# End-of-tile output path reworked: transposed residual and mask streamed through small rings, final transposes removed

A Trainium2 kernel in raw Bass, reviewed for correctness before it was run.

## The reference

~~~python
import numpy as np
import jax
import jax.numpy as jnp
def _softmax(x, axis=-1):
    return jax.nn.softmax(x, axis=axis)
def _gelu(x):
    return jax.nn.gelu(x, approximate=True)
def _silu(x):
    return jax.nn.silu(x)
def _sigmoid(x):
    return jax.nn.sigmoid(x)
def _layernorm(x, axis=-1, eps=1e-05):
    m = jnp.mean(x, axis=axis, keepdims=True)
    v = jnp.var(x, axis=axis, keepdims=True)
    return (x - m) / jnp.sqrt(v + eps)
def _scatter_add(tgt, idx, src, axis=0):
    return tgt.at[idx].add(src)
def _segment_sum(src, seg, n):
    return jax.ops.segment_sum(src, seg, n)
kernel_name = 'mk_adj_preln_d1_adj_r2_c4dc38'
def setup_inputs(seed: int=0):
    np.random.seed(seed)
    _w = jnp.asarray
    def _rec_inputs():
        import jax
        import jax.numpy as jnp
        _gk = jax.random.key(seed)
        x = 7.22e-05 + 1 * jax.random.normal(jax.random.fold_in(_gk, 1), (64, 128, 128), jnp.float32)
        _w = (1.0 + jnp.arange(128, dtype=jnp.float32)) ** (-0.5)
        _w = _w / _w.mean()
        _pij = jnp.clip(0.0625 * _w[:, None] * _w[None, :], 0.0, 1.0)
        _a = jax.random.uniform(jax.random.fold_in(_gk, 2), (64, 128, 128)) < _pij
        _af = _a.astype(jnp.float32)
        adj = _af
        _nm = jnp.ones((64, 128), dtype=bool)
        nodemask = jnp.where(_nm, 1.0, 0.0).astype(jnp.float32)
        return (x, adj, nodemask)
    x, adj, nodemask = _rec_inputs()
    def _L0_gnn_setup():
        import jax, jax.numpy as jnp
        import numpy as np
        B, N, D, C, L = (64, 256, 128, 128, 5)
        EDGE_P = 0.02
        def _gru_cell(m, h, w_ih, w_hh, b_ih, b_hh):
            gi = m @ w_ih.T + b_ih
            gh = h @ w_hh.T + b_hh
            i_r, i_z, i_n = jnp.split(gi, 3, axis=-1)
            h_r, h_z, h_n = jnp.split(gh, 3, axis=-1)
            r = jax.nn.sigmoid(i_r + h_r)
            z = jax.nn.sigmoid(i_z + h_z)
            n = jnp.tanh(i_n + r * h_n)
            return (1.0 - z) * n + z * h
        key = jax.random.key(seed)
        ks = jax.random.split(key, 8)
        x = jax.random.normal(ks[0], (B, N, D), dtype=jnp.float32)
        adj = (jax.random.uniform(ks[1], (B, N, N)) < EDGE_P).astype(jnp.float32)
        mask = jnp.ones((B, N), dtype=jnp.float32)
        s = 1.0 / np.sqrt(C).astype(np.float32)
        weight = jax.random.uniform(ks[2], (L, C, C), minval=-s, maxval=s, dtype=jnp.float32)
        w_ih = jax.random.uniform(ks[3], (3 * C, C), minval=-s, maxval=s, dtype=jnp.float32)
        w_hh = jax.random.uniform(ks[4], (3 * C, C), minval=-s, maxval=s, dtype=jnp.float32)
        b_ih = jax.random.uniform(ks[5], (3 * C,), minval=-s, maxval=s, dtype=jnp.float32)
        b_hh = jax.random.uniform(ks[6], (3 * C,), minval=-s, maxval=s, dtype=jnp.float32)
        return dict(x=x, adj=adj, mask=mask, weight=weight, w_ih=w_ih, w_hh=w_hh, b_ih=b_ih, b_hh=b_hh)
    _L0_gnn_all = _L0_gnn_setup()
    _L0_gnn_in = {k: v for k, v in _L0_gnn_all.items() if k in ('weight', 'w_ih', 'w_hh', 'b_ih', 'b_hh')}
    del _L0_gnn_all
    return {'x': x, 'adj': adj, 'nodemask': nodemask, 'L0_gnn_weight': _L0_gnn_in['weight'], 'L0_gnn_w_ih': _L0_gnn_in['w_ih'], 'L0_gnn_w_hh': _L0_gnn_in['w_hh'], 'L0_gnn_b_ih': _L0_gnn_in['b_ih'], 'L0_gnn_b_hh': _L0_gnn_in['b_hh']}
def reference(x, adj, nodemask, L0_gnn_weight, L0_gnn_w_ih, L0_gnn_w_hh, L0_gnn_b_ih, L0_gnn_b_hh):
    import jax
    import jax.numpy as jnp
    def _L0_gnn_ref(x, adj, mask, weight, w_ih, w_hh, b_ih, b_hh):
        import jax, jax.numpy as jnp
        import numpy as np
        B, N, D, C, L = (64, 256, 128, 128, 5)
        EDGE_P = 0.02
        def _gru_cell(m, h, w_ih, w_hh, b_ih, b_hh):
            gi = m @ w_ih.T + b_ih
            gh = h @ w_hh.T + b_hh
            i_r, i_z, i_n = jnp.split(gi, 3, axis=-1)
            h_r, h_z, h_n = jnp.split(gh, 3, axis=-1)
            r = jax.nn.sigmoid(i_r + h_r)
            z = jax.nn.sigmoid(i_z + h_z)
            n = jnp.tanh(i_n + r * h_n)
            return (1.0 - z) * n + z * h
        A = (adj != 0).astype(x.dtype)
        h = x
        for l in range(weight.shape[0]):
            m = jnp.einsum('bnd,de->bne', h, weight[l])
            agg = jnp.einsum('bij,bid->bjd', A, m)
            h = _gru_cell(agg, h, w_ih, w_hh, b_ih, b_hh)
        return h * mask[..., None]
    h = jnp.maximum(_layernorm(x, axis=-1), 0.0)
    x = x + _L0_gnn_ref(h, adj, nodemask, L0_gnn_weight, L0_gnn_w_ih, L0_gnn_w_hh, L0_gnn_b_ih, L0_gnn_b_hh)
    return x
_drawn_inputs = setup_inputs
def setup_inputs(seed=0):
    import zlib
    import numpy as np
    out = dict(_drawn_inputs(seed))
    spreads = {}
    factors = {}
    for name, (base, spread) in spreads.items():
        noise = np.random.default_rng([zlib.crc32(name.encode()), seed]).standard_normal(out[name].shape)
        drawn = base * np.exp(spread * noise) if base else spread * noise
        out[name] = jnp.asarray(drawn.astype(out[name].dtype))
    for name, factor in factors.items():
        out[name] = (out[name] * factor).astype(out[name].dtype)
    return out
~~~

## The kernel before

This version passed the check below.

~~~python
from contextlib import ExitStack
import concourse.bass as bass
from concourse import mybir
ALU = mybir.AluOpType
ACT = mybir.ActivationFunctionType
AX = mybir.AxisListType
F32 = mybir.dt.float32
F16 = mybir.dt.float16
I32 = mybir.dt.int32
P = 128
TG = 4
TILE = TG * P
GATES = 3
CG = GATES * P
EPS = 1e-05
GROUPS = (4, 6, 6)
RING = 10
ADJ = 4
LN = 3
XSEM = 8
DIRECT = 1
STAGES = 9
EXPONENT = 0x7F800000
TOP = 2.0 ** 14
def gnn_kernel(nc, x, adj, maskT, fold_lhs, w_ihT, w_hhT, bias_ih, bias_hh, ident, out):
    B = x.shape[0]
    L = fold_lhs.shape[1]
    TILES = B // TG
    LAST = L - 1
    FIRST = GROUPS[0]
    starts = [sum(GROUPS[:g]) for g in range(len(GROUPS))]
    units = [(t, l) for t0, size in zip(starts, GROUPS) for l in range(L) for t in range(t0, t0 + size)]
    N = len(units)
    at = {u: K for K, u in enumerate(units)}
    inner = [sum(l < LAST for _, l in units[:K + 1]) for K in range(N)]
    prep = {}
    for t in reversed(range(FIRST, TILES)):
        gap = 3 if t < starts[1] + GROUPS[1] else 4
        prep[t] = min(at[t, 0] - STAGES, prep[t + 1] - gap if t + 1 < TILES else N)
    ends = {}
    for t in range(TILES):
        soon = min(at[t, LAST] + 2, N - 1) if t < TILES - 1 else N
        ends[t] = soon if t >= starts[-1] else max(soon, ends[t - 1] + 3 if t else 0)
    tile_at_stage = [{prep[t] + s: t for t in prep} for s in range(STAGES)]
    ending = {K: [t for t in ends if ends[t] == K] for K in range(N + 1)}
    x_t = x.rearrange("(t g) n d -> t n g d", g=TG)
    adj_t = adj.rearrange("(t g) i j -> t i g j", g=TG)
    out_t = out.rearrange("(t g) n d -> t n g d", g=TG)
    with ExitStack() as ctx:
        def sb(name, shape, dt=F32):
            return ctx.enter_context(nc.sbuf_tensor(name, shape, dt))
        def bank(name):
            return ctx.enter_context(nc.psum_tensor(name, [P, TILE], F32))
        def sem(name):
            return ctx.enter_context(nc.semaphore(name))
        x_all = sb("x_all", [P, TILES, TILE])
        adj_in = sb("adj_in", [P, ADJ, TILE])
        mask_sb = sb("mask_sb", [P, B])
        ident_sb = sb("ident_sb", [P, P])
        ones = sb("ones", [P, P])
        blank = sb("blank", [P, TILE], F16)
        fold_in = sb("fold_in", [P, L * P])
        wih_sb = sb("wih_sb", [P, CG])
        whh_sb = sb("whh_sb", [P, CG])
        table_warm = sb("table_warm", [P, 1])
        u_hi = sb("u_hi", [P, CG], F16)
        u_lo = sb("u_lo", [P, CG], F16)
        v_hi = sb("v_hi", [P, L, CG], F16)
        v_lo = sb("v_lo", [P, L, CG], F16)
        b_ih = sb("b_ih", [P, GATES])
        b_hh = sb("b_hh", [P, GATES])
        b_sum = sb("b_sum", [P, GATES])
        b_hn = sb("b_hn", [P, 1])
        w_max = sb("w_max", [P, 3])
        w_bound = sb("w_bound", [P, 2])
        top = sb("top", [P, 1])
        power = sb("power", [P, 1], I32)
        unscale = sb("unscale", [P, 1])
        scale = sb("scale", [P, 1])
        bn = sb("bn", [P, 2, TG, 6])
        mean_var = sb("mean_var", [P, 2, TG, 2])
        var_eps = sb("var_eps", [P, 2, TG])
        eps = sb("eps", [P, TG])
        neg_half = sb("neg_half", [P, TG])
        rstd = sb("rstd", [P, 2, TG])
        shift = sb("shift", [P, 2, TG])
        h0 = sb("h0", [P, LN, TILE])
        a = sb("a", [P, RING, TILE], F16)
        h = sb("h", [P, RING, TILE])
        hp = ctx.enter_context(nc.sbuf_tensor("hp", [P, RING, 2 * TG, P], F16))
        nat = ctx.enter_context(nc.sbuf_tensor("nat", [P, RING, 2 * TG, P], F16))
        s_hi = sb("s_hi", [P, 2, TILE], F16)
        s_lo = sb("s_lo", [P, 2, TILE], F16)
        r = sb("r", [P, TILE])
        z = sb("z", [P, 2, TILE])
        rhn = sb("rhn", [P, TILE])
        zh = sb("zh", [P, 2, TILE])
        ps_r, ps_z, ps_hn = bank("ps_r"), bank("ps_z"), bank("ps_hn")
        ps_in = (bank("ps_in0"), bank("ps_in1"))
        ps_s, ps_t, ps_f = bank("ps_s"), bank("ps_t"), bank("ps_f")
        x_loaded = [sem(f"x_loaded{i}") for i in range(XSEM)]
        adj_loaded = [sem(f"adj_loaded{i}") for i in range(ADJ)]
        nat_loaded = [sem(f"nat_loaded{i}") for i in range(RING)]
        hp_loaded = [sem(f"hp_loaded{i}") for i in range(RING)]
        stored = sem("stored")
        whh_loaded, wih_loaded, fold_loaded = sem("whh_loaded"), sem("wih_loaded"), sem("fold_loaded")
        bias_loaded, mask_loaded, ident_loaded = sem("bias_loaded"), sem("mask_loaded"), sem("ident_loaded")
        blank_set = sem("blank_set")
        consts_set, w_max_done, bound_mm, top_done = sem("consts_set"), sem("w_max_done"), sem("bound_mm"), sem("top_done")
        w_bound_done, power_done, unscale_done, scale_done = sem("w_bound_done"), sem("power_done"), sem("unscale_done"), sem("scale_done")
        bias_done, u_hi_done, u_lo_done = sem("bias_done"), sem("u_hi_done"), sem("u_lo_done")
        v_mm, v_hi_done, v_lo_done = sem("v_mm"), sem("v_hi_done"), sem("v_lo_done")
        bn_done, aggr_done, var_done, rstd_done = sem("bn_done"), sem("aggr_done"), sem("var_done"), sem("rstd_done")
        shift_done, h0_done, a_done, t_mm = sem("shift_done"), sem("h0_done"), sem("a_done"), sem("t_mm")
        nat_hi_init, nat_lo_init = sem("nat_hi_init"), sem("nat_lo_init")
        h_hi_init, h_lo_init, h_init = sem("h_hi_init"), sem("h_lo_init"), sem("h_init")
        s_mm, r_mm, z_mm, in_mm, f_mm = sem("s_mm"), sem("r_mm"), sem("z_mm"), sem("in_mm"), sem("f_mm")
        s_hi_done, s_lo_done = sem("s_hi_done"), sem("s_lo_done")
        r_done, z_done, n_done = sem("r_done"), sem("z_done"), sem("n_done")
        rhn_done, npre_done, zn_done, h_done = sem("rhn_done"), sem("npre_done"), sem("zn_done"), sem("h_done")
        zh_done, out_done = sem("zh_done"), sem("out_done")
        h_hi_done, h_lo_done = sem("h_hi_done"), sem("h_lo_done")
        def ps_end(t):
            return ps_t if t >= starts[-1] and t % 2 else ps_f
        def block_of(tile_ap, q):
            return tile_ap[:, q * P:(q + 1) * P]
        def h_hi(t):
            return hp[:, t % RING, 0:TG].rearrange("p g c -> p (g c)")
        def h_lo(t):
            return hp[:, t % RING, TG:2 * TG].rearrange("p g c -> p (g c)")
        def nat_hi(t):
            return nat[:, t % RING, 0:TG].rearrange("p g c -> p (g c)")
        def nat_lo(t):
            return nat[:, t % RING, TG:2 * TG].rearrange("p g c -> p (g c)")
        def pair(buffer, t):
            return buffer[:, t % RING].rearrange("p g c -> p (g c)")
        def folding(K):
            return (K + 2) // FIRST if K % FIRST == FIRST - 2 and K < LAST * FIRST else 0
        block = ctx.enter_context(nc.Block())
        @block.sync
        def _(sp):
            def load_x(t):
                if t >= XSEM:
                    sp.wait_ge(x_loaded[t % XSEM], 16 * (t // XSEM))
                sp.dma_start(x_all[:, t].rearrange("p (g d) -> p g d", g=TG), x_t[t]).then_inc(x_loaded[t % XSEM], 16)
            def load_adj(t):
                if t >= ADJ:
                    sp.wait_ge(a_done, t - ADJ + 1)
                sp.dma_start(adj_in[:, t % ADJ].rearrange("p (g d) -> p g d", g=TG), adj_t[t]).then_inc(
                    adj_loaded[t % ADJ], 16)
            def transpose_first(t):
                sp.wait_ge(nat_lo_init, t + 1)
                if t >= RING:
                    sp.wait_ge(r_mm, at[t - RING, LAST] + 1)
                sp.dma_start_transpose(hp[:, t % RING], pair(nat, t)).then_inc(hp_loaded[t % RING], 16)
            def transpose(K):
                t = units[K][0]
                sp.wait_ge(h_lo_done, inner[K])
                sp.dma_start_transpose(nat[:, t % RING], pair(hp, t)).then_inc(nat_loaded[t % RING], 16)
            def store(t):
                sp.wait_ge(out_done, t + 1)
                sp.dma_start(out_t[t], x_all[:, t].rearrange("p (g d) -> p g d", g=TG)).then_inc(stored, 16)
            load_x(0)
            sp.dma_start(fold_in[:].rearrange("p (l d) -> p l d", l=L), fold_lhs).then_inc(fold_loaded, 16)
            load_x(1)
            for t in range(2, FIRST):
                load_adj(t - 2)
                load_x(t)
            for t in range(FIRST - 2, FIRST):
                load_adj(t)
            for t in range(FIRST, XSEM):
                load_x(t)
            for t in range(DIRECT, FIRST):
                transpose_first(t)
            for K in range(1, N + 3):
                if K - 1 < N and units[K - 1][1] < LAST:
                    transpose(K - 1)
                if K in tile_at_stage[0]:
                    load_adj(tile_at_stage[0][K])
                    if tile_at_stage[0][K] + FIRST < TILES:
                        load_x(tile_at_stage[0][K] + FIRST)
                if K in tile_at_stage[6]:
                    transpose_first(tile_at_stage[6][K])
                for t in ending.get(K - 1, ()):
                    store(t)
            sp.wait_ge(stored, 16 * TILES)
        @block.tensor
        def _(pe):
            def three(ps, w_hi, w_lo, m_hi, m_lo, start, stop):
                nc.tensor.matmul(ps[:], w_hi, m_hi, start=start, stop=False)
                nc.tensor.matmul(ps[:], w_hi, m_lo, start=False, stop=False)
                return nc.tensor.matmul(ps[:], w_lo, m_hi, start=False, stop=stop)
            def h_product(K, k, ps):
                t = units[K][0]
                three(ps, block_of(u_hi, k), block_of(u_lo, k), h_hi(t), h_lo(t), True, k == 2)
            def h_products(K):
                t, l = units[K]
                if l == 0 and t < DIRECT:
                    pe.wait_ge(h_lo_init, t + 1)
                elif l == 0:
                    pe.wait_ge(hp_loaded[t % RING], 16 * (t // RING + (t % RING >= DIRECT)))
                else:
                    pe.wait_ge(h_lo_done, inner[at[t, l - 1]])
                if K:
                    pe.wait_ge(r_done, K)
                h_product(K, 0, ps_r)
                if K:
                    pe.wait_ge(z_done, K)
                h_product(K, 1, ps_z)
                if K:
                    pe.wait_ge(rhn_done, K)
                h_product(K, 2, ps_hn)
            def s_product(K, k, ps):
                t, l = units[K]
                return three(ps, block_of(v_hi[:, l], k), block_of(v_lo[:, l], k),
                             s_hi[:, K % 2], s_lo[:, K % 2], k == 2, True)
            def aggregate(K):
                t, l = units[K]
                if l == 0:
                    pe.wait_ge(nat_lo_init, t + 1)
                    pe.wait_ge(a_done, t + 1)
                else:
                    pe.wait_ge(nat_loaded[t % RING], 16 * (t // RING * LAST + l))
                if K:
                    pe.wait_ge(s_lo_done, K)
                for q in range(TG):
                    a_q = block_of(a[:, t % RING], q)
                    nc.tensor.matmul(block_of(ps_s, q), block_of(nat_hi(t), q), a_q, start=True, stop=False)
                    last = nc.tensor.matmul(block_of(ps_s, q), block_of(nat_lo(t), q), a_q, start=False, stop=True)
                last.then_inc(s_mm, 1)
            def transpose_first(t):
                pe.wait_ge(h0_done, 2 * t + 2)
                if t:
                    pe.wait_ge(h_init, t)
                for q in range(TG):
                    last = nc.tensor.transpose(block_of(ps_t, q), block_of(h0[:, t % LN], q), ident_sb[:])
                last.then_inc(t_mm, 1)
            def transpose_last(t):
                pe.wait_ge(h_done, at[t, LAST] + 1)
                if t > starts[-1]:
                    pe.wait_ge(out_done, t - 1)
                elif t:
                    pe.wait_ge(out_done, t)
                for q in range(TG):
                    last = nc.tensor.transpose(block_of(ps_end(t), q), block_of(h[:, t % RING], q), ident_sb[:])
                last.then_inc(f_mm, 1)
            def fold(l):
                if l:
                    pe.wait_ge(v_lo_done, l)
                nc.tensor.matmul(ps_f[:, 0:CG], block_of(fold_in, l), wih_sb[:], start=True, stop=True).then_inc(v_mm, 1)
            def awake(count):
                for _ in range(count):
                    nc.tensor.matmul(ps_in[0][:], block_of(blank, 0), blank[:], start=True, stop=True)
            def first():
                pe.wait_ge(blank_set, 1)
                awake(18)
                pe.wait_ge(consts_set, 3)
                pe.wait_ge(w_bound_done, 1)
                nc.tensor.matmul(ps_s[:, 0:2], ones[:], w_bound[:], start=True, stop=True).then_inc(bound_mm, 1)
                pe.wait_ge(ident_loaded, 16)
                transpose_first(0)
                fold(0)
                awake(8)
                pe.wait_ge(top_done, 1)
                pe.wait_ge(u_lo_done, 1)
            first()
            for K in range(N):
                h_products(K)
                if K == 0:
                    aggregate(0)
                    transpose_first(1)
                pe.wait_ge(s_lo_done, K + 1)
                if K < L * FIRST and K % FIRST == 0:
                    pe.wait_ge(v_lo_done, units[K][1] + 1)
                s_product(K, 0, ps_r).then_inc(r_mm, 1)
                s_product(K, 1, ps_z).then_inc(z_mm, 1)
                if 2 <= K + 1 < FIRST:
                    transpose_first(K + 1)
                if K in tile_at_stage[5]:
                    transpose_first(tile_at_stage[5][K])
                if K + 1 < N:
                    for t in ending[K]:
                        transpose_last(t)
                    aggregate(K + 1)
                if K >= 2:
                    pe.wait_ge(h_done, K - 1)
                s_product(K, 2, ps_in[K % 2]).then_inc(in_mm, 1)
                if folding(K):
                    fold(folding(K))
            for K in (N - 1, N):
                for t in ending[K]:
                    transpose_last(t)
        @block.scalar
        def _(act):
            def layernorm(t, half):
                act.wait_ge(shift_done, t + 1)
                if t >= LN:
                    act.wait_ge(nat_lo_init, t - LN + 1)
                    act.wait_ge(t_mm, t - LN + 1)
                for q in (2 * half, 2 * half + 1):
                    last = nc.scalar.activation(block_of(h0[:, t % LN], q), block_of(x_all[:, t], q), ACT.Relu,
                                                bias=shift[:, t % 2, q:q + 1], scale=rstd[:, t % 2, q:q + 1])
                last.then_inc(h0_done, 1)
            def natural_high(t):
                act.wait_ge(h0_done, 2 * t + 2)
                if t >= RING:
                    act.wait_ge(s_mm, at[t - RING, LAST] + 1)
                nc.scalar.activation(nat_hi(t), h0[:, t % LN], ACT.Relu).then_inc(nat_hi_init, 1)
            def transposed_high(t):
                act.wait_ge(t_mm, t + 1)
                nc.scalar.activation(h_hi(t), ps_t[:], ACT.Relu).then_inc(h_hi_init, 1)
            def transposed(t):
                act.wait_ge(t_mm, t + 1)
                if t < DIRECT:
                    act.wait_ge(h_lo_init, t + 1)
                if t >= RING:
                    act.wait_ge(f_mm, t - RING + 1)
                nc.scalar.activation(h[:, t % RING], ps_t[:], ACT.Relu).then_inc(h_init, 1)
            def s_high(K):
                act.wait_ge(s_mm, K + 1)
                nc.scalar.copy(s_hi[:, K % 2], ps_s[:]).then_inc(s_hi_done, 1)
            def gate_r(K):
                act.wait_ge(r_mm, K + 1)
                if K:
                    act.wait_ge(rhn_done, K)
                nc.scalar.activation(r[:], ps_r[:], ACT.Sigmoid, bias=b_sum[:, 0:1], scale=unscale[:, 0:1]).then_inc(r_done, 1)
            def gate_z(K):
                act.wait_ge(z_mm, K + 1)
                if K >= 2:
                    act.wait_ge(h_done, K - 1)
                nc.scalar.activation(z[:, K % 2], ps_z[:], ACT.Sigmoid, bias=b_sum[:, 1:2], scale=unscale[:, 0:1]).then_inc(z_done, 1)
            def gate_n(K):
                act.wait_ge(npre_done, K + 1)
                nc.scalar.activation(ps_in[K % 2][:], ps_in[K % 2][:], ACT.Tanh, bias=b_ih[:, 2:3],
                                     scale=unscale[:, 0:1]).then_inc(n_done, 1)
            def state_high(K):
                act.wait_ge(h_done, K + 1)
                t = units[K][0]
                nc.scalar.copy(h_hi(t), h[:, t % RING]).then_inc(h_hi_done, 1)
            def v_high(l):
                act.wait_ge(v_mm, l + 1)
                nc.scalar.activation(v_hi[:, l], ps_f[:, 0:CG], ACT.Copy, scale=scale[:, 0:1]).then_inc(v_hi_done, 1)
            def first():
                act.dma_start(whh_sb[:], w_hhT).then_inc(whh_loaded, 16)
                act.dma_start(wih_sb[:], w_ihT).then_inc(wih_loaded, 16)
                act.wait_ge(consts_set, 2)
                nc.scalar.activation(table_warm[:], eps[:, 0:1], ACT.Sigmoid)
                layernorm(0, 0)
                layernorm(0, 1)
                transposed_high(0)
                act.wait_ge(whh_loaded, 16)
                act.wait_ge(scale_done, 1)
                nc.scalar.activation(u_hi[:], whh_sb[:], ACT.Copy, scale=scale[:, 0:1]).then_inc(u_hi_done, 1)
                natural_high(0)
                transposed(0)
                layernorm(1, 0)
                layernorm(1, 1)
                v_high(0)
                s_high(0)
                natural_high(1)
                if DIRECT > 1:
                    transposed_high(1)
                act.wait_ge(bias_done, 2)
            first()
            for K in range(N):
                gate_r(K)
                gate_z(K)
                if K + 1 < N:
                    s_high(K + 1)
                if K and units[K - 1][1] < LAST:
                    state_high(K - 1)
                if K < FIRST - 2:
                    layernorm(K + 2, 0)
                gate_n(K)
                if folding(K):
                    v_high(folding(K))
                if K < FIRST - 2:
                    layernorm(K + 2, 1)
                    natural_high(K + 2)
                if K < FIRST - 1:
                    transposed(K + 1)
                if K in tile_at_stage[3]:
                    layernorm(tile_at_stage[3][K], 0)
                if K in tile_at_stage[4]:
                    layernorm(tile_at_stage[4][K], 1)
                if K in tile_at_stage[5]:
                    natural_high(tile_at_stage[5][K])
                if K in tile_at_stage[6]:
                    transposed(tile_at_stage[6][K])
        @block.vector
        def _(dve):
            def moments(t):
                dve.wait_ge(x_loaded[t % XSEM], 16 * (t // XSEM + 1))
                if t >= 2:
                    dve.wait_ge(aggr_done, t - 1)
                for q in range(TG):
                    last = nc.vector.bn_stats(bn[:, t % 2, q], block_of(x_all[:, t], q))
                last.then_inc(bn_done, 1)
            def aggregate(t):
                dve.wait_ge(bn_done, t + 1)
                if t >= 2:
                    dve.wait_ge(var_done, t - 1)
                    dve.wait_ge(shift_done, t - 1)
                for q in range(TG):
                    last = nc.vector.bn_aggr(mean_var[:, t % 2, q], bn[:, t % 2, q])
                last.then_inc(aggr_done, 1)
            def first_adjacency(t):
                dve.wait_ge(adj_loaded[t], 16)
                nc.vector.tensor_scalar(a[:, t], adj_in[:, t], 0.0, None, ALU.not_equal).then_inc(a_done, 1)
            def shift_of(t):
                dve.wait_ge(rstd_done, t + 1)
                if t >= 2:
                    dve.wait_ge(h0_done, 2 * (t - 1))
                nc.vector.scalar_tensor_tensor(out=shift[:, t % 2], in0=mean_var[:, t % 2, :, 0], scalar=-1.0,
                                               in1=rstd[:, t % 2], op0=ALU.mult, op1=ALU.mult).then_inc(shift_done, 1)
            def transposed_low(t):
                dve.wait_ge(h_hi_init, t + 1)
                nc.vector.scalar_tensor_tensor(out=h_lo(t), in0=ps_t[:], scalar=0.0, in1=h_hi(t),
                                               op0=ALU.max, op1=ALU.subtract).then_inc(h_lo_init, 1)
            def s_low(K):
                dve.wait_ge(s_hi_done, K + 1)
                nc.vector.tensor_tensor(s_lo[:, K % 2], ps_s[:], s_hi[:, K % 2], ALU.subtract).then_inc(s_lo_done, 1)
            def r_times_hn(K):
                dve.wait_ge(r_done, K + 1)
                nc.vector.scalar_tensor_tensor(out=rhn[:], in0=ps_hn[:], scalar=b_hn[:, 0:1], in1=r[:],
                                               op0=ALU.add, op1=ALU.mult).then_inc(rhn_done, 1)
            def n_input(K):
                dve.wait_ge(in_mm, K + 1)
                dve.wait_ge(rhn_done, K + 1)
                nc.vector.tensor_tensor(ps_in[K % 2][:], ps_in[K % 2][:], rhn[:], ALU.add).then_inc(npre_done, 1)
            def new_state(K):
                t = units[K][0]
                dve.wait_ge(n_done, K + 1)
                nc.vector.scalar_tensor_tensor(out=ps_in[K % 2][:], in0=z[:, K % 2], scalar=1.0, in1=ps_in[K % 2][:],
                                               op0=ALU.subtract, op1=ALU.mult).then_inc(zn_done, 1)
                dve.wait_ge(zh_done, K + 1)
                dve.wait_ge(zn_done, K + 1)
                nc.vector.tensor_tensor(h[:, t % RING], zh[:, K % 2], ps_in[K % 2][:], ALU.subtract).then_inc(h_done, 1)
            def final(t):
                if t == 0:
                    dve.wait_ge(mask_loaded, 16)
                dve.wait_ge(f_mm, t + 1)
                for q in range(TG):
                    x_q = block_of(x_all[:, t], q)
                    last = nc.vector.scalar_tensor_tensor(
                        out=x_q, in0=block_of(ps_end(t), q), scalar=mask_sb[:, t * TG + q:t * TG + q + 1],
                        in1=x_q, op0=ALU.mult, op1=ALU.add)
                last.then_inc(out_done, 1)
            def v_low(l):
                dve.wait_ge(v_hi_done, l + 1)
                nc.vector.scalar_tensor_tensor(out=v_lo[:, l], in0=ps_f[:, 0:CG], scalar=scale[:, 0:1], in1=v_hi[:, l],
                                               op0=ALU.mult, op1=ALU.subtract).then_inc(v_lo_done, 1)
            def weight_scale():
                dve.wait_ge(whh_loaded, 16)
                nc.vector.tensor_reduce(w_bound[:, 0:1], whh_sb[:], AX.X, ALU.max, apply_absolute_value=True)
                dve.wait_ge(wih_loaded, 16)
                nc.vector.tensor_reduce(w_max[:, 0:1], wih_sb[:], AX.X, ALU.max, apply_absolute_value=True)
                dve.wait_ge(fold_loaded, 16)
                nc.vector.tensor_reduce(w_max[:, 1:2], fold_in[:], AX.X, ALU.max,
                                        apply_absolute_value=True).then_inc(w_max_done, 1)
                dve.wait_ge(w_max_done, 1)
                nc.vector.tensor_tensor(w_bound[:, 1:2], w_max[:, 0:1], w_max[:, 1:2], ALU.mult).then_inc(w_bound_done, 1)
            def scale_from_bound():
                dve.wait_ge(bound_mm, 1)
                nc.vector.tensor_reduce(top[:], ps_s[:, 0:2], AX.X, ALU.max).then_inc(top_done, 1)
                dve.wait_ge(top_done, 1)
                nc.vector.tensor_scalar(power[:], top[:].bitcast(I32), EXPONENT, None, ALU.bitwise_and).then_inc(power_done, 1)
                dve.wait_ge(power_done, 1)
                nc.vector.tensor_scalar(unscale[:], power[:].bitcast(F32), 1.0 / TOP, 2.0 ** -100, ALU.mult,
                                        ALU.max).then_inc(unscale_done, 1)
                dve.wait_ge(unscale_done, 1)
                nc.vector.reciprocal(scale[:], unscale[:]).then_inc(scale_done, 1)
            def u_low():
                dve.wait_ge(u_hi_done, 1)
                nc.vector.scalar_tensor_tensor(out=u_lo[:], in0=whh_sb[:], scalar=scale[:, 0:1], in1=u_hi[:],
                                               op0=ALU.mult, op1=ALU.subtract).then_inc(u_lo_done, 1)
            def biases():
                dve.wait_ge(bias_loaded, 32)
                nc.vector.tensor_tensor(b_sum[:], b_ih[:], b_hh[:], ALU.add).then_inc(bias_done, 1)
                nc.vector.tensor_scalar(b_hn[:], b_hh[:, 2:3], scale[:, 0:1], None, ALU.mult).then_inc(bias_done, 1)
            def first():
                nc.vector.memset(blank[:], 0.0).then_inc(blank_set, 1)
                moments(0)
                aggregate(0)
                weight_scale()
                shift_of(0)
                moments(1)
                aggregate(1)
                scale_from_bound()
                transposed_low(0)
                u_low()
                shift_of(1)
                first_adjacency(0)
                moments(2)
                aggregate(2)
                v_low(0)
                s_low(0)
                first_adjacency(1)
                shift_of(2)
                dve.wait_ge(scale_done, 1)
                biases()
                if DIRECT > 1:
                    transposed_low(1)
                dve.wait_ge(bias_done, 2)
            first()
            for K in range(N):
                r_times_hn(K)
                n_input(K)
                if K + 1 < N:
                    s_low(K + 1)
                if K == 0:
                    moments(3)
                    aggregate(3)
                if K < FIRST - 2:
                    first_adjacency(K + 2)
                    if K:
                        shift_of(K + 2)
                if K in tile_at_stage[0]:
                    moments(tile_at_stage[0][K])
                if K in tile_at_stage[1]:
                    aggregate(tile_at_stage[1][K])
                if K in tile_at_stage[2]:
                    shift_of(tile_at_stage[2][K])
                for t in ending[K]:
                    final(t)
                new_state(K)
                if folding(K):
                    v_low(folding(K))
            for K in (N,):
                for t in ending[K]:
                    final(t)
        @block.gpsimd
        def _(pool):
            def inverse_std(t):
                pool.wait_ge(aggr_done, t + 1)
                if t >= 2:
                    pool.wait_ge(shift_done, t - 1)
                    pool.wait_ge(h0_done, 2 * (t - 1))
                nc.gpsimd.tensor_tensor(var_eps[:, t % 2], mean_var[:, t % 2, :, 1], eps[:], ALU.add).then_inc(var_done, 1)
                pool.wait_ge(var_done, t + 1)
                nc.gpsimd.tensor_tensor(rstd[:, t % 2], var_eps[:, t % 2], neg_half[:], ALU.pow).then_inc(rstd_done, 1)
            def natural_low(t):
                pool.wait_ge(nat_hi_init, t + 1)
                nc.gpsimd.tensor_tensor(nat_lo(t), h0[:, t % LN], nat_hi(t), ALU.subtract).then_inc(nat_lo_init, 1)
            def adjacency(t):
                pool.wait_ge(adj_loaded[t % ADJ], 16 * (t // ADJ + 1))
                if t >= RING:
                    pool.wait_ge(s_mm, at[t - RING, LAST] + 1)
                nc.gpsimd.tensor_scalar(a[:, t % RING], adj_in[:, t % ADJ], 0.0, 0.0, ALU.is_equal, ALU.is_equal).then_inc(a_done, 1)
            def kept(K):
                t, l = units[K]
                pool.wait_ge(z_done, K + 1)
                if l == 0:
                    pool.wait_ge(h_init, t + 1)
                if K >= 2:
                    pool.wait_ge(h_done, K - 1)
                nc.gpsimd.tensor_tensor(zh[:, K % 2], z[:, K % 2], h[:, t % RING], ALU.mult).then_inc(zh_done, 1)
            def state_low(K):
                t = units[K][0]
                pool.wait_ge(h_hi_done, inner[K])
                nc.gpsimd.tensor_tensor(h_lo(t), h[:, t % RING], h_hi(t), ALU.subtract).then_inc(h_lo_done, 1)
            def first():
                nc.gpsimd.memset(eps[:], EPS).then_inc(consts_set, 1)
                nc.gpsimd.memset(neg_half[:], -0.5).then_inc(consts_set, 1)
                nc.gpsimd.memset(ones[:], 1.0).then_inc(consts_set, 1)
                pool.dma_start(ident_sb[:], ident).then_inc(ident_loaded, 16)
                pool.dma_start(b_ih[:], bias_ih).then_inc(bias_loaded, 16)
                pool.dma_start(b_hh[:], bias_hh).then_inc(bias_loaded, 16)
                pool.dma_start(mask_sb[:], maskT).then_inc(mask_loaded, 16)
                pool.wait_ge(consts_set, 2)
                inverse_std(0)
                inverse_std(1)
                natural_low(0)
                inverse_std(2)
                natural_low(1)
            first()
            for K in range(N):
                kept(K)
                if K < FIRST - 2:
                    natural_low(K + 2)
                if K and units[K - 1][1] < LAST:
                    state_low(K - 1)
                if K + 3 < FIRST:
                    inverse_std(K + 3)
                if K in tile_at_stage[1]:
                    inverse_std(tile_at_stage[1][K])
                if K in tile_at_stage[2]:
                    adjacency(tile_at_stage[2][K])
                if K in tile_at_stage[5]:
                    natural_low(tile_at_stage[5][K])
def kernel(x, adj, nodemask, L0_gnn_weight, L0_gnn_w_ih, L0_gnn_w_hh, L0_gnn_b_ih, L0_gnn_b_hh):
    import numpy as np
    import concourse.bacc as bacc
    from concourse.bass_utils import run_bass_kernel_spmd
    nc = bacc.Bacc("TRN2", target_bir_lowering=False, num_devices=1)
    laid_out = {
        "x": np.asarray(x),
        "adj": np.asarray(adj),
        "maskT": np.asarray(nodemask).T,
        "fold_lhs": np.asarray(L0_gnn_weight).transpose(2, 0, 1),
        "w_ihT": np.asarray(L0_gnn_w_ih).T,
        "w_hhT": np.asarray(L0_gnn_w_hh).T,
        "bias_ih": np.asarray(L0_gnn_b_ih).reshape(GATES, P).T,
        "bias_hh": np.asarray(L0_gnn_b_hh).reshape(GATES, P).T,
        "ident": np.eye(P, dtype=np.float32),
    }
    arrays, args = {}, []
    for name, a in laid_out.items():
        a = np.ascontiguousarray(a)
        arrays[f"in_{name}"] = a
        args.append(nc.dram_tensor(f"in_{name}", a.shape, mybir.dt.from_np(a.dtype), kind="ExternalInput").ap())
    out = nc.dram_tensor("out_0", np.asarray(x).shape, F32, kind="ExternalOutput").ap()
    gnn_kernel(nc, *args, out)
    r = run_bass_kernel_spmd(nc, [arrays], core_ids=[0])
    return r.results[0]["out_0"]
~~~

## The change

The final PE transposes are dropped: the last state stays in its feature-by-node layout, and the host supplies `xT`, takes a transposed output and transposes it back. The resident `x_all` becomes an eight-slot ring `x_in`. A three-slot ring (`x_out`, `mask_in`) prefetches the residual and the broadcast mask six units ahead of each tile's end. GpSimd multiplies mask and state, VectorE adds the residual, and SP stores the tile, which takes work off the tensor engine and PSUM.

~~~diff
--- before.py
+++ after.py
@@ -16,14 +16,16 @@
 GROUPS = (4, 6, 6)
 RING = 10
 ADJ = 4
 LN = 3
-XSEM = 8
+XRING = 8
+FRING = 3
 DIRECT = 1
+FETCH = 6
 STAGES = 9
 EXPONENT = 0x7F800000
 TOP = 2.0 ** 14
-def gnn_kernel(nc, x, adj, maskT, fold_lhs, w_ihT, w_hhT, bias_ih, bias_hh, ident, out):
+def gnn_kernel(nc, x, xT, adj, mask_row, fold_lhs, w_ihT, w_hhT, bias_ih, bias_hh, ident, out):
     B = x.shape[0]
     L = fold_lhs.shape[1]
     TILES = B // TG
     LAST = L - 1
@@ -38,25 +40,29 @@
         gap = 3 if t < starts[1] + GROUPS[1] else 4
         prep[t] = min(at[t, 0] - STAGES, prep[t + 1] - gap if t + 1 < TILES else N)
     ends = {}
     for t in range(TILES):
-        soon = min(at[t, LAST] + 2, N - 1) if t < TILES - 1 else N
-        ends[t] = soon if t >= starts[-1] else max(soon, ends[t - 1] + 3 if t else 0)
+        soon = at[t, LAST] + 1
+        ends[t] = soon if t >= starts[-1] or not t else max(soon, ends[t - 1] + 3)
     tile_at_stage = [{prep[t] + s: t for t in prep} for s in range(STAGES)]
     ending = {K: [t for t in ends if ends[t] == K] for K in range(N + 1)}
+    fetching = {K: [t for t in ends if ends[t] - FETCH == K] for K in range(N + 1)}
     x_t = x.rearrange("(t g) n d -> t n g d", g=TG)
     adj_t = adj.rearrange("(t g) i j -> t i g j", g=TG)
-    out_t = out.rearrange("(t g) n d -> t n g d", g=TG)
+    xT_t = xT.rearrange("d (t c) -> t d c", c=TILE)
+    mask_t = mask_row.rearrange("(t c) -> t c", c=TILE)
+    out_t = out.rearrange("d (t c) -> t d c", c=TILE)
     with ExitStack() as ctx:
         def sb(name, shape, dt=F32):
             return ctx.enter_context(nc.sbuf_tensor(name, shape, dt))
         def bank(name):
             return ctx.enter_context(nc.psum_tensor(name, [P, TILE], F32))
         def sem(name):
             return ctx.enter_context(nc.semaphore(name))
-        x_all = sb("x_all", [P, TILES, TILE])
+        x_in = sb("x_in", [P, XRING, TILE])
         adj_in = sb("adj_in", [P, ADJ, TILE])
-        mask_sb = sb("mask_sb", [P, B])
+        mask_in = sb("mask_in", [P, FRING, TILE])
+        x_out = sb("x_out", [P, FRING, TILE])
         ident_sb = sb("ident_sb", [P, P])
         ones = sb("ones", [P, P])
         blank = sb("blank", [P, TILE], F16)
         fold_in = sb("fold_in", [P, L * P])
@@ -97,15 +103,16 @@
         zh = sb("zh", [P, 2, TILE])
         ps_r, ps_z, ps_hn = bank("ps_r"), bank("ps_z"), bank("ps_hn")
         ps_in = (bank("ps_in0"), bank("ps_in1"))
         ps_s, ps_t, ps_f = bank("ps_s"), bank("ps_t"), bank("ps_f")
-        x_loaded = [sem(f"x_loaded{i}") for i in range(XSEM)]
+        x_loaded = [sem(f"x_loaded{i}") for i in range(XRING)]
         adj_loaded = [sem(f"adj_loaded{i}") for i in range(ADJ)]
         nat_loaded = [sem(f"nat_loaded{i}") for i in range(RING)]
         hp_loaded = [sem(f"hp_loaded{i}") for i in range(RING)]
-        stored = sem("stored")
+        ends_loaded = [sem(f"ends_loaded{i}") for i in range(FRING)]
+        stored = [sem(f"stored{i}") for i in range(FRING)]
         whh_loaded, wih_loaded, fold_loaded = sem("whh_loaded"), sem("wih_loaded"), sem("fold_loaded")
-        bias_loaded, mask_loaded, ident_loaded = sem("bias_loaded"), sem("mask_loaded"), sem("ident_loaded")
+        bias_loaded, ident_loaded = sem("bias_loaded"), sem("ident_loaded")
         blank_set = sem("blank_set")
         consts_set, w_max_done, bound_mm, top_done = sem("consts_set"), sem("w_max_done"), sem("bound_mm"), sem("top_done")
         w_bound_done, power_done, unscale_done, scale_done = sem("w_bound_done"), sem("power_done"), sem("unscale_done"), sem("scale_done")
         bias_done, u_hi_done, u_lo_done = sem("bias_done"), sem("u_hi_done"), sem("u_lo_done")
@@ -113,16 +120,14 @@
         bn_done, aggr_done, var_done, rstd_done = sem("bn_done"), sem("aggr_done"), sem("var_done"), sem("rstd_done")
         shift_done, h0_done, a_done, t_mm = sem("shift_done"), sem("h0_done"), sem("a_done"), sem("t_mm")
         nat_hi_init, nat_lo_init = sem("nat_hi_init"), sem("nat_lo_init")
         h_hi_init, h_lo_init, h_init = sem("h_hi_init"), sem("h_lo_init"), sem("h_init")
-        s_mm, r_mm, z_mm, in_mm, f_mm = sem("s_mm"), sem("r_mm"), sem("z_mm"), sem("in_mm"), sem("f_mm")
+        s_mm, r_mm, z_mm, in_mm = sem("s_mm"), sem("r_mm"), sem("z_mm"), sem("in_mm")
         s_hi_done, s_lo_done = sem("s_hi_done"), sem("s_lo_done")
         r_done, z_done, n_done = sem("r_done"), sem("z_done"), sem("n_done")
         rhn_done, npre_done, zn_done, h_done = sem("rhn_done"), sem("npre_done"), sem("zn_done"), sem("h_done")
-        zh_done, out_done = sem("zh_done"), sem("out_done")
+        zh_done, masked, out_done = sem("zh_done"), sem("masked"), sem("out_done")
         h_hi_done, h_lo_done = sem("h_hi_done"), sem("h_lo_done")
-        def ps_end(t):
-            return ps_t if t >= starts[-1] and t % 2 else ps_f
         def block_of(tile_ap, q):
             return tile_ap[:, q * P:(q + 1) * P]
         def h_hi(t):
             return hp[:, t % RING, 0:TG].rearrange("p g c -> p (g c)")
@@ -139,11 +144,11 @@
         block = ctx.enter_context(nc.Block())
         @block.sync
         def _(sp):
             def load_x(t):
-                if t >= XSEM:
-                    sp.wait_ge(x_loaded[t % XSEM], 16 * (t // XSEM))
-                sp.dma_start(x_all[:, t].rearrange("p (g d) -> p g d", g=TG), x_t[t]).then_inc(x_loaded[t % XSEM], 16)
+                if t >= XRING:
+                    sp.wait_ge(h0_done, 2 * (t - XRING + 1))
+                sp.dma_start(x_in[:, t % XRING].rearrange("p (g d) -> p g d", g=TG), x_t[t]).then_inc(x_loaded[t % XRING], 16)
             def load_adj(t):
                 if t >= ADJ:
                     sp.wait_ge(a_done, t - ADJ + 1)
                 sp.dma_start(adj_in[:, t % ADJ].rearrange("p (g d) -> p g d", g=TG), adj_t[t]).then_inc(
@@ -156,20 +161,26 @@
             def transpose(K):
                 t = units[K][0]
                 sp.wait_ge(h_lo_done, inner[K])
                 sp.dma_start_transpose(nat[:, t % RING], pair(hp, t)).then_inc(nat_loaded[t % RING], 16)
+            def load_ends(t):
+                f = t % FRING
+                if t >= FRING:
+                    sp.wait_ge(stored[f], 16 * (t // FRING))
+                sp.dma_start(x_out[:, f], xT_t[t]).then_inc(ends_loaded[f], 16)
+                sp.dma_start(mask_in[:, f], mask_t[t].partition_broadcast(P)).then_inc(ends_loaded[f], 16)
             def store(t):
                 sp.wait_ge(out_done, t + 1)
-                sp.dma_start(out_t[t], x_all[:, t].rearrange("p (g d) -> p g d", g=TG)).then_inc(stored, 16)
+                sp.dma_start(out_t[t], x_out[:, t % FRING]).then_inc(stored[t % FRING], 16)
             load_x(0)
             sp.dma_start(fold_in[:].rearrange("p (l d) -> p l d", l=L), fold_lhs).then_inc(fold_loaded, 16)
             load_x(1)
             for t in range(2, FIRST):
                 load_adj(t - 2)
                 load_x(t)
             for t in range(FIRST - 2, FIRST):
                 load_adj(t)
-            for t in range(FIRST, XSEM):
+            for t in range(FIRST, XRING):
                 load_x(t)
             for t in range(DIRECT, FIRST):
                 transpose_first(t)
             for K in range(1, N + 3):
@@ -182,9 +193,12 @@
                 if K in tile_at_stage[6]:
                     transpose_first(tile_at_stage[6][K])
                 for t in ending.get(K - 1, ()):
                     store(t)
-            sp.wait_ge(stored, 16 * TILES)
+                for t in fetching.get(K, ()):
+                    load_ends(t)
+            for f in range(FRING):
+                sp.wait_ge(stored[f], 16 * len(range(f, TILES, FRING)))
         @block.tensor
         def _(pe):
             def three(ps, w_hi, w_lo, m_hi, m_lo, start, stop):
                 nc.tensor.matmul(ps[:], w_hi, m_hi, start=start, stop=False)
@@ -234,17 +248,8 @@
                     pe.wait_ge(h_init, t)
                 for q in range(TG):
                     last = nc.tensor.transpose(block_of(ps_t, q), block_of(h0[:, t % LN], q), ident_sb[:])
                 last.then_inc(t_mm, 1)
-            def transpose_last(t):
-                pe.wait_ge(h_done, at[t, LAST] + 1)
-                if t > starts[-1]:
-                    pe.wait_ge(out_done, t - 1)
-                elif t:
-                    pe.wait_ge(out_done, t)
-                for q in range(TG):
-                    last = nc.tensor.transpose(block_of(ps_end(t), q), block_of(h[:, t % RING], q), ident_sb[:])
-                last.then_inc(f_mm, 1)
             def fold(l):
                 if l:
                     pe.wait_ge(v_lo_done, l)
                 nc.tensor.matmul(ps_f[:, 0:CG], block_of(fold_in, l), wih_sb[:], start=True, stop=True).then_inc(v_mm, 1)
@@ -278,28 +283,23 @@
                     transpose_first(K + 1)
                 if K in tile_at_stage[5]:
                     transpose_first(tile_at_stage[5][K])
                 if K + 1 < N:
-                    for t in ending[K]:
-                        transpose_last(t)
                     aggregate(K + 1)
                 if K >= 2:
                     pe.wait_ge(h_done, K - 1)
                 s_product(K, 2, ps_in[K % 2]).then_inc(in_mm, 1)
                 if folding(K):
                     fold(folding(K))
-            for K in (N - 1, N):
-                for t in ending[K]:
-                    transpose_last(t)
         @block.scalar
         def _(act):
             def layernorm(t, half):
                 act.wait_ge(shift_done, t + 1)
                 if t >= LN:
                     act.wait_ge(nat_lo_init, t - LN + 1)
                     act.wait_ge(t_mm, t - LN + 1)
                 for q in (2 * half, 2 * half + 1):
-                    last = nc.scalar.activation(block_of(h0[:, t % LN], q), block_of(x_all[:, t], q), ACT.Relu,
+                    last = nc.scalar.activation(block_of(h0[:, t % LN], q), block_of(x_in[:, t % XRING], q), ACT.Relu,
                                                 bias=shift[:, t % 2, q:q + 1], scale=rstd[:, t % 2, q:q + 1])
                 last.then_inc(h0_done, 1)
             def natural_high(t):
                 act.wait_ge(h0_done, 2 * t + 2)
@@ -313,9 +313,9 @@
                 act.wait_ge(t_mm, t + 1)
                 if t < DIRECT:
                     act.wait_ge(h_lo_init, t + 1)
                 if t >= RING:
-                    act.wait_ge(f_mm, t - RING + 1)
+                    act.wait_ge(masked, t - RING + 1)
                 nc.scalar.activation(h[:, t % RING], ps_t[:], ACT.Relu).then_inc(h_init, 1)
             def s_high(K):
                 act.wait_ge(s_mm, K + 1)
                 nc.scalar.copy(s_hi[:, K % 2], ps_s[:]).then_inc(s_hi_done, 1)
@@ -389,13 +389,13 @@
                     transposed(tile_at_stage[6][K])
         @block.vector
         def _(dve):
             def moments(t):
-                dve.wait_ge(x_loaded[t % XSEM], 16 * (t // XSEM + 1))
+                dve.wait_ge(x_loaded[t % XRING], 16 * (t // XRING + 1))
                 if t >= 2:
                     dve.wait_ge(aggr_done, t - 1)
                 for q in range(TG):
-                    last = nc.vector.bn_stats(bn[:, t % 2, q], block_of(x_all[:, t], q))
+                    last = nc.vector.bn_stats(bn[:, t % 2, q], block_of(x_in[:, t % XRING], q))
                 last.then_inc(bn_done, 1)
             def aggregate(t):
                 dve.wait_ge(bn_done, t + 1)
                 if t >= 2:
@@ -436,17 +436,11 @@
                 dve.wait_ge(zh_done, K + 1)
                 dve.wait_ge(zn_done, K + 1)
                 nc.vector.tensor_tensor(h[:, t % RING], zh[:, K % 2], ps_in[K % 2][:], ALU.subtract).then_inc(h_done, 1)
             def final(t):
-                if t == 0:
-                    dve.wait_ge(mask_loaded, 16)
-                dve.wait_ge(f_mm, t + 1)
-                for q in range(TG):
-                    x_q = block_of(x_all[:, t], q)
-                    last = nc.vector.scalar_tensor_tensor(
-                        out=x_q, in0=block_of(ps_end(t), q), scalar=mask_sb[:, t * TG + q:t * TG + q + 1],
-                        in1=x_q, op0=ALU.mult, op1=ALU.add)
-                last.then_inc(out_done, 1)
+                dve.wait_ge(masked, t + 1)
+                nc.vector.tensor_tensor(x_out[:, t % FRING], x_out[:, t % FRING], mask_in[:, t % FRING],
+                                        ALU.add).then_inc(out_done, 1)
             def v_low(l):
                 dve.wait_ge(v_hi_done, l + 1)
                 nc.vector.scalar_tensor_tensor(out=v_lo[:, l], in0=ps_f[:, 0:CG], scalar=scale[:, 0:1], in1=v_hi[:, l],
                                                op0=ALU.mult, op1=ALU.subtract).then_inc(v_lo_done, 1)
@@ -558,24 +552,32 @@
             def state_low(K):
                 t = units[K][0]
                 pool.wait_ge(h_hi_done, inner[K])
                 nc.gpsimd.tensor_tensor(h_lo(t), h[:, t % RING], h_hi(t), ALU.subtract).then_inc(h_lo_done, 1)
+            def masked_state(t):
+                f = t % FRING
+                pool.wait_ge(ends_loaded[f], 32 * (t // FRING + 1))
+                pool.wait_ge(h_done, at[t, LAST] + 1)
+                nc.gpsimd.tensor_tensor(mask_in[:, f], mask_in[:, f], h[:, t % RING], ALU.mult).then_inc(masked, 1)
             def first():
                 nc.gpsimd.memset(eps[:], EPS).then_inc(consts_set, 1)
                 nc.gpsimd.memset(neg_half[:], -0.5).then_inc(consts_set, 1)
                 nc.gpsimd.memset(ones[:], 1.0).then_inc(consts_set, 1)
                 pool.dma_start(ident_sb[:], ident).then_inc(ident_loaded, 16)
                 pool.dma_start(b_ih[:], bias_ih).then_inc(bias_loaded, 16)
                 pool.dma_start(b_hh[:], bias_hh).then_inc(bias_loaded, 16)
-                pool.dma_start(mask_sb[:], maskT).then_inc(mask_loaded, 16)
                 pool.wait_ge(consts_set, 2)
                 inverse_std(0)
                 inverse_std(1)
                 natural_low(0)
                 inverse_std(2)
                 natural_low(1)
             first()
-            for K in range(N):
+            for K in range(N + 1):
+                for t in ending[K]:
+                    masked_state(t)
+                if K == N:
+                    break
                 kept(K)
                 if K < FIRST - 2:
                     natural_low(K + 2)
                 if K and units[K - 1][1] < LAST:
@@ -594,10 +596,11 @@
     from concourse.bass_utils import run_bass_kernel_spmd
     nc = bacc.Bacc("TRN2", target_bir_lowering=False, num_devices=1)
     laid_out = {
         "x": np.asarray(x),
+        "xT": np.asarray(x).transpose(2, 0, 1).reshape(P, -1),
         "adj": np.asarray(adj),
-        "maskT": np.asarray(nodemask).T,
+        "mask_row": np.asarray(nodemask).reshape(-1),
         "fold_lhs": np.asarray(L0_gnn_weight).transpose(2, 0, 1),
         "w_ihT": np.asarray(L0_gnn_w_ih).T,
         "w_hhT": np.asarray(L0_gnn_w_hh).T,
         "bias_ih": np.asarray(L0_gnn_b_ih).reshape(GATES, P).T,
@@ -608,8 +611,9 @@
     for name, a in laid_out.items():
         a = np.ascontiguousarray(a)
         arrays[f"in_{name}"] = a
         args.append(nc.dram_tensor(f"in_{name}", a.shape, mybir.dt.from_np(a.dtype), kind="ExternalInput").ap())
-    out = nc.dram_tensor("out_0", np.asarray(x).shape, F32, kind="ExternalOutput").ap()
+    out = nc.dram_tensor("out_0", laid_out["xT"].shape, F32, kind="ExternalOutput").ap()
     gnn_kernel(nc, *args, out)
     r = run_bass_kernel_spmd(nc, [arrays], core_ids=[0])
-    return r.results[0]["out_0"]
+    b, n, d = np.asarray(x).shape
+    return np.ascontiguousarray(r.results[0]["out_0"].reshape(d, b, n).transpose(1, 2, 0))
~~~

## The check

The check is the build for the chip, then a run in the instruction-level simulator with its race detector on. The run must end, and the outputs must be finite and agree with the reference within bounds. The ways it can end:

A. it passes
B. a data race: two accesses to the same memory (SBUF, PSUM or DRAM) that nothing orders, a PSUM bank conflict among them
C. a semaphore race: a wait that different increments can meet, or an increment or clear that is not ordered with a wait and can change what the wait sees
D. deadlock or hang: instructions wait on each other for ever, whether the build finds the cycle, the simulator stops, or the run times out
E. NaN or inf turns up in an output or on the way
F. wrong values: finite, but they differ from the reference by more than the check allows
G. a read of memory that was never written or still holds another tile's data, or an access out of bounds
H. the build refuses the kernel: no space, an operand or instruction that the hardware rules do not allow, or a check of the builder such as low-precision accumulation
I. the chip stops the program with an error

## The review, before the run

**Schedule with numbers.** `TILES`=16, `L`=5, `N`=80, `starts`=[0,4,10]. The last units `at[t, LAST]` are 16..19, 44..49 and 74..79. The new `ends` for tiles 0..15 are 17, 20, 23, 26, 45, 48, 51, 54, 57, 60, 75, 76, 77, 78, 79, 80. With `FETCH = 6`, SP prefetches at 11, 14, 17, 20, 39, 42, 45, 48, 51, 54, 69, 70, 71, 72, 73, 74. It stores tile t in trip `ends[t] + 1`.

**Least trusted place: SP order of `load_ends` against `store`.** `load_ends(t)` runs `sp.wait_ge(stored[f], 16 * (t // FRING))`, so the store of tile t-3 must already have been issued by the same in-order SP stream. The Trainium skill, "DMA: Bandwidth & Descriptors", says that semaphore waits happen on the issuing sequencer. A wait that cannot be met therefore blocks every later SP instruction.

- Tile 7: fetch in trip 48, store(4) in trip 46, fine.
- Tiles 8 and 9: fetch in 51 and 54, stores of 5 and 6 in 49 and 52, fine.
- Tiles 10, 11 and 12: fetch in 69, 70 and 71, stores of 7, 8 and 9 in 55, 58 and 61, fine.
- Tile 13: fetch in trip 72. f=1 and the wait is `stored[1] >= 64`. Slot 1 serves tiles 1, 4, 7 and 10, so store(10) must have finished. `ends[10]` is 75, so store(10) comes in SP trip 76, behind this wait.

SP waits in trip 72 for a DMA that it would issue in trip 76. No other engine increments `stored`. In the last group tiles end one unit apart, so a prefetch distance of 6 needs more than three slots; the earlier spacing of 3 hid this.

The stall spreads. SP has issued `transpose(71)` but never reaches `transpose(72)` and `transpose(73)`. PE's `aggregate(78)` (t=14, l=4) then waits for ever on `nat_loaded[4] >= 128`. The other engines stop behind it.

**Checked and found safe.**
- `x_in` reuse: `load_x(t)` waits `h0_done >= 2*(t-7)`, so both layernorm halves of tile t-8 have read the slot. VectorE's `moments` precedes them through `bn_done`, `aggr_done`, `rstd_done` and `shift_done`. x 8..15 are requested well after their predecessors' layernorms.
- `x_loaded`: the second 16 on a slot comes only after `moments(t-8)` has passed its wait.
- `ends_loaded[f]`: two DMAs of 16 and a wait for `32 * (t // FRING + 1)`, the full total. The next pair waits for the slot's store, so no partial sum can satisfy the wait.
- `mask_in`: DMA, then GpSimd in place, then VectorE through `masked`, then reuse through `out_done` and `stored`. `x_out` follows the same chain.
- `h` ring: GpSimd reads after `h_done >= at[t, LAST] + 1`; `transposed(t)` overwrites only after `masked >= t-9`. Tile 15's overwrite in trip 52 follows `masked_state(5)` in trip 48.
- GpSimd/VectorE order: `masked_state` in pool trip K needs `new_state(K-1)` at the latest, which needs `kept(K-1)`, already issued. `final` in VectorE trip K needs only that. No cycle there.
- PSUM: the end transposes are gone. `ps_f` serves only the folds and `ps_t` only the first transposes. GpSimd touches no PSUM.
- Layout: `xT` is d by (b n), a tile's 512 columns are its four graphs, and `h` has the same (g, node) free order. The mask row matches, and the host transpose inverts the layout.
- Space: x, mask and output rings take about 28 KiB per partition in place of 32 KiB. The semaphores added are few.
- Numerics: mask multiply and residual add remain fp32.
- `partition_broadcast(P)` on a one-dimensional DRAM row is the only unfamiliar build form. A repeated DMA source is allowed.

Chances: A 2%, B 1%, C 1%, D 92%, E 0%, F 1%, G 1%, H 2%, I 0%.

Forecast: D.

## The result

The version deadlocked.

~~~text
DeadlockException: Deadlock detected!
simulate(): machine quiescent with 7 timeline(s) still parked — deadlock:
  core 0 I-3152: parked on SemWait { wait: SyncWait { sync_type: semaphore, id: 116, ant_name: Some("nat_loaded4"), wait_mode: sem_ge_imm, wait_value: Some(128), wait_reg: None }, receive_overhead_ns: 12 }
  core 0 I-322: parked on SemWait { wait: SyncWait { sync_type: semaphore, id: 136, ant_name: Some("stored1"), wait_mode: sem_ge_imm, wait_value: Some(64), wait_reg: None }, receive_overhead_ns: 0 }
  core 0 I-4374: parked on SemWait { wait: SyncWait { sync_type: semaphore, id: 171, ant_name: Some("s_mm"), wait_mode: sem_ge_imm, wait_value: Some(79), wait_reg: None }, receive_overhead_ns: 8 }
  core 0 I-4376: parked on DeviceAcquire { device: Engine { engine: Activation, component: WAIT_STAGE }, role: OTHER, parts: DeviceParts { mask: 65535, mode: 0 } }
  core 0 I-4378: parked on DeviceAcquire { device: Engine { engine: Activation, component: WAIT_STAGE }, role: OTHER, parts: DeviceParts { mask: 65535, mode: 0 } }
  core 0 I-5642: parked on SemWait { wait: SyncWait { sync_type: semaphore, id: 174, ant_name: Some("in_mm"), wait_mode: sem_ge_imm, wait_value: Some(78), wait_reg: None }, receive_overhead_ns: 11 }
  core 0 I-6260: parked on SemWait { wait: SyncWait { sync_type: semaphore, id: 133, ant_name: Some("ends_loaded1"), wait_mode: sem_ge_imm, wait_value: Some(160), wait_reg: None }, receive_overhead_ns: 8 }
  Core 0: SP waits for an instruction of its own.
  Core 0: SP is stuck at I-322 (DMACopy, kernel.py:169): stored1 (Sem136) is 48 and must be >= 64. SP I-335 (DMACopy, kernel.py:173) would add 16, but comes 8 instructions after this wait, on the same engine; 1 more instruction would add to it.
  Core 0: PL is stuck at I-6260 (EventSemaphore, just before kernel.py:560): ends_loaded1 (Sem133) is 128 and must be >= 160. SP I-322 (DMACopy, kernel.py:169) would add 16, but SP is stuck at it; 1 more instruction would add to it.
  Core 0: ACT is stuck at I-4374 (TensorCopy, kernel.py:321): s_mm (Sem171) is 78 and must be >= 79. PE I-3160 (Matmult, kernel.py:243) would add 1, but comes 8 instructions after I-3152, where PE is stuck; 1 more instruction would add to it.
  Core 0: DVE is stuck at I-5642 (EventSemaphore, just before kernel.py:430): in_mm (Sem174) is 77 and must be >= 78. PE I-3164 (Matmult, kernel.py:206) would add 1, but comes 11 instructions after I-3152, where PE is stuck; 2 more instructions would add to it.
[cut]
~~~

## The repair

A later version passed the same check. Against the failing version:

~~~diff
--- before.py
+++ after.py
@@ -18,7 +18,7 @@
 ADJ = 4
 LN = 3
 XRING = 8
-FRING = 3
+FRING = 6
 DIRECT = 1
 FETCH = 6
 STAGES = 9
~~~

## Why

**The lines.** The fault lies between three choices: `FRING = 3`, `FETCH = 6`, and a last group whose tiles end one unit apart. Inside `load_ends`, `sp.wait_ge(stored[f], 16 * (t // FRING))` demands that the store of tile t-3 has finished. That store is issued by the same engine, SP.

**Code order on SP.** Each trip K runs `transpose(K - 1)` if that unit has one, the loads and first transposes that fall in that trip, then any `store` for `ending.get(K - 1, ())`, then any `load_ends` for `fetching.get(K, ())`. Tile t is therefore fetched in trip `ends[t] - 6` and stored in trip `ends[t] + 1`. With `N` = 80, `ends` for tiles 9 to 15 is 60, 75, 76, 77, 78, 79, 80.

- Waiter: `load_ends(13)` in trip 72, slot 13 % 3 = 1, value 16 * 4 = 64.
- Holder: `store(10)` in trip 76, later in the same stream.

Only tiles 1, 4 and 7 have been stored from slot 1, so the count is 48. The tool says the same: "stored1 (Sem136) is 48 and must be >= 64". It adds that the store "comes 8 instructions after this wait, on the same engine".

The eight can be counted from the code, with waits not counted: the mask DMA of tile 13, `transpose(72)`, two DMAs of tile 14, `transpose(73)`, two DMAs of tile 15, and `store(10)`.

SP thus waits for itself. The store's own condition, `out_done >= 11`, was already met: VectorE is parked in `n_input(77)`, past `final(10)` of trip 75.

**How the others stop.**

- GpSimd runs on to `masked_state(13)` in its trip 78. It needs `ends_loaded1` at 32 * 5 = 160; tiles 1, 4, 7 and 10 give 128. Both missing increments belong to SP's `load_ends(13)`.
- PE reaches `aggregate(78)`, tile 14, layer 4, in its trip 77. It needs `nat_loaded4` at 128, which `transpose(72)` would complete; SP issues that in trip 73.
- That aggregate stands before PE's last `s_product` of trip 77. So VectorE's `n_input(77)` waits for `in_mm` 78, and ScalarE's `s_high(78)` waits for that aggregate's own increment, `s_mm` 79.

**Why earlier tiles pass.** Store before fetch needs `ends[t] - ends[t - FRING] >= FETCH + 1`, that is 7. In the middle group the spacing of 3 gives 9 for three slots. Tile 12 has 77 - 60 = 17. Tile 13 has 78 - 75 = 3.

**The repair.** Its single changed line is `FRING = 6`. The buffers, both semaphore lists, the slot index and every wait value on those semaphores derive from it.

Tiles 10 to 15 then wait for the stores of tiles 4 to 9, issued in trips 46 to 61. The fetches come in trips 69 to 74. Tiles 6 to 9 wait for tiles 0 to 3, whose stores lie in trips 18 to 27. No fetch now waits for a later store, so this is a cure. Tiles 3 to 5 no longer wait, because each now has a slot of its own; every reuse of a slot still waits for the store that frees it.

The price is three more slots in each of two buffers, 2 KiB a slot: 12 KiB per partition, and six more semaphores. That version passed.

At `FETCH = 6`, six is the smallest ring by this arithmetic: four fails at tile 14 (79 - 75 = 4) and five at tile 15 (80 - 75 = 5). Keeping three slots would need `FETCH` of at most 2. None of these other settings was run, and nothing shown says how they compare in time.

## On a chip

The same hang would occur on a chip, ending in an execution timeout, because SP's wait depends on a DMA that SP issues only after it. This rests on the code's order and on the Trainium skill, "DMA: Bandwidth & Descriptors", which places semaphore waits on the issuing sequencer before dispatch; no chip run is shown.

## The review in hindsight

The review was right. The deciding step was to list `ends` as numbers and set each fetch trip beside the trip of the store it waits for, up to "Slot 1 serves tiles 1, 4, 7 and 10, so store(10) must have finished" against "store(10) comes in SP trip 76, behind this wait". It did not stop at the middle group, where the spacing of 3 makes three slots look sufficient. The predicted PE wait, `nat_loaded[4] >= 128`, matches the tool to the value.

One small flaw: "The other engines stop behind it" puts every other engine behind PE. GpSimd is held directly by SP, at `ends_loaded1` 128 of 160, so the missing fetch alone would have stopped the run. Tiles 3 to 6 were left out of the fetch table; the same arithmetic clears them.

## What to carry to other kernels

When one in-order engine both refills a ring slot and issues the store that frees it, tabulate the trip of each refill against the trip of the store it waits for, over every tile. Check the smallest gap between the ends of two tiles that share a slot against the prefetch distance plus the delay of the store; that gap may occur only in the last group. If the freeing store comes later in the same stream and nothing else raises its semaphore, the wait can never be met, even when the store's data is ready.
